# A change to a kernel

A Trainium2 kernel in raw Bass. Each change is traced through the code before it is run; then its result is given, and at the end why.

## The inputs

From the reference program:

~~~python
kernel_name = 'mk_gnn_preln_d1_gnn_r16_673c24'
~~~

The reference program's inputs, by name, type and shape:

~~~text
x: float32 [1024, 512]
src: int32 [16384]
dst: int32 [16384]
L0_gnn_cond: float32 [16, 256, 512]
L0_gnn_bn_w: float32 [512]
L0_gnn_bn_b: float32 [512]
L0_gnn_gcn_in_w: float32 [512, 512]
L0_gnn_gcn_in_b: float32 [512]
L0_gnn_gcn_out_w: float32 [512, 512]
L0_gnn_gcn_out_b: float32 [512]
L0_gnn_Wq: float32 [4, 512, 512]
L0_gnn_Wk: float32 [4, 512, 512]
L0_gnn_Wv: float32 [4, 512, 512]
L0_gnn_Wo: float32 [4, 512, 512]
L0_gnn_ln2_w: float32 [4, 512]
L0_gnn_ln2_b: float32 [4, 512]
L0_gnn_ln3_w: float32 [4, 512]
L0_gnn_ln3_b: float32 [4, 512]
L0_gnn_geglu_w: float32 [4, 512, 4096]
L0_gnn_geglu_b: float32 [4, 4096]
L0_gnn_ffo_w: float32 [4, 2048, 512]
L0_gnn_ffo_b: float32 [4, 512]
~~~

## The kernel

This version passes the check below. Parts that the changes do not touch are left out, as marked.

~~~python
import concourse.bass as bass
from concourse import mybir
from contextlib import ExitStack
def gnn_preln_kernel(
    nc: bass.Bass,
    x: bass.AP,
    src: bass.AP,
    dst: bass.AP,
    condT: bass.AP,
    pieces: bass.AP,
    cols: bass.AP,
    rows: bass.AP,
    out: bass.AP,
):
# ... lines 15 to 22 left out
    P = 128
    N, D = x.shape
    NT, KC = N // P, D // P
# ... lines 26 to 28 left out
    E = src.shape[0] * src.shape[1]
    CHUNKS = E // P
    HALF = N // 2
# ... lines 32 to 34 left out
    PIECES = 4 * MG
    FIRST_PIECES = 10
    COL = {"bn_w": 0, "bn_b": 4, "ln2_w": 8, "ln2_b": 24, "ln3_w": 40, "ln3_b": 56, "geglu_b": 72}
    EPS = 1e-5
    FLUSHES = 3
# ... lines 40 to 47 stand in the diff
    Q_SCALE = 0.125
    assert NT == GROUPS and L * 32 == 128 and FLUSH * FLUSHES == CHUNKS + NT - 1 and CHUNKS == P
    assert MID_LOW == MID_HIGH
    assert P * SHIFT * MINUS == -(MID_LOW + DIGIT * MID_HIGH) and FLUSH * P + 1 <= 2 * MID_LOW + 1
    assert (FLUSH * P + 1) * DIGIT - DIGIT * MID_HIGH - MID_LOW < 2.0 ** 24 and MID_LOW + DIGIT * MID_HIGH < 2.0 ** 24
    with ExitStack() as ctx:
        def sb(name, shape, dt, where=ctx):
            return where.enter_context(nc.sbuf_tensor(name, shape, dt))
        def sem(name):
            return ctx.enter_context(nc.semaphore(name))
# ... lines 58 to 76 left out
        x_stats = sb("x_stats", [P, NT, 6], f32)
        x_mv = sb("x_mv", [P, NT, 2], f32)
# ... lines 79 to 98 left out
        (h,), (oh_s, oh_d, iota0, iota1, shift, minus, before, ones16, ind, ge, per_col, need_row), (_, raw0) = overlay(
            [("h", [P, NT, D], f32)],
            [("oh_s", [P, RING, P], f16), ("oh_d", [P, RING, HALF], f16), ("iota0", [P, SLOTS + 1], f16),
             ("iota1", [P, HALF], f16), ("shift", [P, HALF], f16), ("minus", [P, P], f16),
# ... lines 103 to 105 left out
        (w_hi,), (_, dig_h, xs_a) = overlay(
            [("w_hi", [P, 4, KC, D], f32r)],
            [("over_wq_hi", [P, KC, D], f32), ("dig_h", [P, NT, HALF], f32), ("xs_a", [P, NT // 2, D], f32)])
        (w_lo,), (_, dig_l, xs_b) = overlay(
            [("w_lo", [P, 4, KC, D], f32r)],
            [("over_wq_lo", [P, KC, D], f32), ("dig_l", [P, NT, HALF], f32), ("xs_b", [P, NT // 2, D], f32)])
        (at_hi,), cond, xT3 = overlay(
            [("at_hi", [P, NT, N], f32r)],
            [(f"cond{s}_{part}", [P, KC, 2 * M], f32r) for s in range(2) for part in ("hi", "lo")],
            [(f"xT3{s}_{part}", [P, KC, HALF], f32r) for s in range(2) for part in ("hi", "lo")])
# ... lines 116 to 122 left out
        (x0T,), (oh_s2, oh_d2), (at16,), (xs_2,), (kT_hi, kT_lo, pT), (wf_hi, wf_lo) = overlay(
            [("x0T", [P, KC, N], f32)],
            [("oh_s2", [P, RING, P], f16), ("oh_d2", [P, RING, HALF], f16)],
# ... lines 126 to 130 left out
        (d_low, d_high), (xs_hi,), (at16b,), (pe_, pn, q_sb, z2, xT2_hi, xT2_lo), (f0_hi, f0_lo) = overlay(
            [("d_low", [P, CHUNKS, 32], f16), ("d_high", [P, 32, CHUNKS], f16)],
# ... lines 133 to 141 left out
        (ends_i, low_i, pay, d5, chunk, lane, srt, bank_i), (qbd_hi, qbd_lo), (gel, ff) = overlay(
            [("ends_i", [P, 2, CHUNKS], i32), ("low_i", [P, CHUNKS], i32), ("pay", [P, 2, CHUNKS], f32),
             ("d5", [P, 2, CHUNKS], f16), ("chunk", [P, CHUNKS], f32),
             ("lane", [P, CHUNKS], f32), ("srt", [P, 4, SLOTS], f32), ("bank_i", [P, SLOTS], i32)],
# ... lines 146 to 151 left out
        strip = ind[:, :, :].rearrange("p b n -> p (b n)")[:, 0:HALF + 3 * P]
        one_of = [ind[:, 3, :], ind[:, 7, :]]
        upto = dig_l[:, 0, :].bitcast(f16).rearrange("p (b n) -> p b n", n=P)
        d5_i = dig_l[:, 1, 0:2 * CHUNKS].bitcast(i32).rearrange("p (a n) -> p a n", a=2)
        blk_i = dig_l[:, 2, 0:CHUNKS].bitcast(i32)
# ... lines 157 to 176 left out
        def low_of(t):
            return dig_l[:, t, 0:HALF // 2].bitcast(i16)
        def low_sum(t):
            return counts[:, t, 0:HALF // 2].bitcast(i16)
# ... lines 181 to 187 left out
        pos, chunk_up = ps[:, 7, 0:CHUNKS], ps[:, 7, CHUNKS:2 * CHUNKS]
# ... lines 189 to 197 left out
        ends_ok, ind_ok, d5_ok, pay_ok = sem("ends_ok"), sem("ind_ok"), sem("d5_ok"), sem("pay_ok")
        col_mm, col_ok, upto_ok, n_mm, need_ok = (sem("col_mm"), sem("col_ok"), sem("upto_ok"), sem("n_mm"),
                                                  sem("need_ok"))
        strip_ok, a_acc = sem("strip_ok"), sem("a_acc")
# ... lines 202 to 212 stand in the diff
        a_digit, a_low, a_dec = sem("a_digit"), sem("a_low"), sem("a_dec")
        xs_lo_odd, agg_half = sem("xs_lo_odd"), sem("agg_half")
        deg_mm, deg_ok, dinv_ok = sem("deg_mm"), sem("deg_ok"), sem("dinv_ok")
        g_mm, xs_ok, xs_hi_ok, xs_lo_ok, agg_mm, gcn_ok = (
            sem("g_mm"), sem("xs_ok"), sem("xs_hi_ok"), sem("xs_lo_ok"), sem("agg_mm"), sem("gcn_ok"))
        hT_mm = sem("hT_mm")
        w_hi_ok, w_ok = sem("w_hi_ok"), sem("w_ok")
# ... lines 220 to 244 left out
        def attn_place(part, which, half):
            return (w_hi, w_lo)[part][:, which, 2 * half:2 * half + 2, :].rearrange("p k n -> p (k n)")
        def up_place(part, a, r):
            return (wg_hi, wg_lo)[part][:, a, 2 * r:2 * r + 2].rearrange("p k v n -> p (k v n)")
        def mlp_place(part, j, a, s):
            if s == 0:
                return (wf_hi, wf_lo)[part][:, a].rearrange("p c n -> p (c n)")
            if s == 3 or (isinstance(j, int) and 2 * j + a == MG - 1):
                return attn_place(part, j, a)
            return up_place(part, 1 - a, s - 1)
        @block.sync
        def _(sp):
            sp.dma_start(ends_i[:, 0, :], src).then_inc(ends_in, 16)
            sp.dma_start(ends_i[:, 1, :], dst).then_inc(ends_in, 16)
            for half in range(2):
                r = slice(half * NT // 2, (half + 1) * NT // 2)
                sp.dma_start(x1[:, r, :], x.rearrange("(t p) d -> p t d", p=P)[:, r, :]).then_inc(x_in[half], 16)
            sp.dma_start(cols_sb[:, :], cols).then_inc(cols_in, 16)
            sp.dma_start(bias_row[:, :], rows[0:1, :].partition_broadcast(P)).then_inc(row_in, 16)
            def piece(n, slot, first=False):
                if not first:
                    sp.wait_ge(w_ok, n - 1)
# ... lines 267 to 273 left out
            sp.wait_ge(oh_used, CHUNKS + FLUSH * FLUSHES)
# ... lines 275 to 282 left out
            sp.wait_ge(w_ok, FIRST_PIECES)
# ... lines 284 to 290 left out
            with sp.Fori(0, L) as l:
# ... lines 292 to 295 left out
                with sp.Fori(0, MG // 2) as j:
                    for a in range(2):
                        for r in range(4):
                            n = FIRST_PIECES + PIECES * l + 8 * j + 4 * a + r
                            sp.wait_ge(w_ok, n - 1)
# ... lines 301 to 303 left out
                sp.wait_ge(w_ok, FIRST_PIECES + PIECES * l + PIECES)
# ... lines 305 to 309 left out
            sp.wait_ge(w_ok, FIRST_PIECES + PIECES * L)
            for half, buf in enumerate((xs_a, xs_b)):
                r = slice(half * NT // 2, (half + 1) * NT // 2)
                sp.dma_start(buf[:, :, :], x.rearrange("(t p) d -> p t d", p=P)[:, r, :])\
                  .then_inc(res_in[half], 16)
            for t in range(NT):
                sp.wait_ge(res_ok, t + 1)
# ... lines 317 to 321 left out
        def _(pool):
# ... lines 323 to 330 left out
            pool.iota(iota0[:, :], pattern=[[1, SLOTS + 1]], base=0, channel_multiplier=0,
# ... lines 332 to 334 left out
            pool.iota(iota1[:, :], pattern=[[1, HALF]], base=1, channel_multiplier=0,
# ... lines 336 to 339 left out
                wait_apart(pool, ln, 2 * k + 2)
                pool.tensor_scalar(veps[:, :], mv[:, 1:2], EPS, None, ALU.add).then_inc(rs, 1)
                pool.wait_ge(rs, 2 * k + 1)
                pool.tensor_tensor(rstd[:, :], veps[:, :], mhalf[:, 0:1], ALU.pow).then_inc(rs, 1)
# ... lines 344 to 357 stand in the diff
                pool.tensor_scalar(x_veps[:, part], x_mv[:, part, 1], EPS, None, ALU.add).then_inc(x_rs, 1)
                pool.wait_ge(x_rs, 4 * half + 1)
                pool.tensor_tensor(x_rstd[:, part], x_veps[:, part], mhalf[:, part], ALU.pow).then_inc(x_rs, 1)
                pool.wait_ge(x_rs, 4 * half + 2)
# ... lines 362 to 367 stand in the diff
            pool.tensor_tensor(x_veps[:, KC:2 * KC], x_veps[:, 0:KC], mhalf[:, 0:KC], ALU.pow).then_inc(b_rs, 1)
            pool.wait_ge(deg_ok, 1)
            pool.tensor_tensor(dinv[:, :], deg[:, :], mhalf[:, :], ALU.pow).then_inc(dinv_ok, 1)
            def zero_q():
                pool.memset(bits(qbd_hi[:, :, :, :]), 0.0).then_inc(qb_zero, 1)
                pool.memset(bits(qbd_lo[:, :, :, :]), 0.0).then_inc(qb_zero, 1)
            def xs_split(use, step):
                for t in range(0, NT, step):
                    pool.wait_ge(xs_hi_ok, NT * use + t + 1)
                    pool.tensor_tensor(xs_lo[:, t, :], xs_of(use, t), bits(xs_hi[:, t, :]), ALU.subtract)\
# ... lines 378 to 381 left out
            with pool.Fori(0, L) as l:
                norm0 = 2 * NT * l
                def x2_low(g):
                    pool.wait_ge(x2_hi_ok, GROUPS * l + g + 1)
                    pool.tensor_tensor(xT2_lo[:, :, :].rearrange("p k n -> p (k n)"), full[:, 0, :],
                                       bits(xT2_hi[:, :, :].rearrange("p k n -> p (k n)")),
                                       ALU.subtract).then_inc(x2_ok, 1)
# ... lines 389 to 394 left out
                def x3_low(t):
                    r = slice(t % 4 * P, (t % 4 + 1) * P)
                    pool.wait_ge(x3_hi_ok, NT * l + t + 1)
                    for ks in (slice(0, 2), slice(2, KC)):
                        last = pool.tensor_tensor(xT3_lo[t // 4][:, ks, r],
                                                  full[:, t % 2, :].rearrange("p (k n) -> p k n", n=P)[:, ks, :],
                                                  bits(xT3_hi[t // 4][:, ks, r]), ALU.subtract)
                    last.then_inc(x3_ok, 1)
                def f_low(j, a, s):
                    half, c = s // 2, s % 2
                    pool.wait_ge(f_hi_ok, 32 * l + 8 * j + 4 * a + s + 1)
                    pool.tensor_tensor(f_lo[a][:, c, half * HALF:(half + 1) * HALF], ff[:, s % 2, :],
                                       bits(f_hi[a][:, c, half * HALF:(half + 1) * HALF]),
                                       ALU.subtract).then_inc(f_ok, 1)
                def weights_low(j, a, s):
                    w_low(FIRST_PIECES + PIECES * l + 8 * j + 4 * a + 2 + s, s % 2,
# ... lines 411 to 437 left out
            for t in range(NT):
                pool.wait_ge(y_hi, KC + t + 1)
                pool.tensor_tensor(yT_lo[:, :, t * P:(t + 1) * P],
                                   full[:, t % 2, :].rearrange("p (k n) -> p k n", n=P),
                                   bits(yT_hi[:, :, t * P:(t + 1) * P]), ALU.subtract).then_inc(y_lo, 1)
            xs_split(1, 2)
        @block.scalar
        def _(act):
            def w_high(n, slot, place):
                wait_apart(act, stage_in[slot], 8 * n + (16 if slot == 0 else 8))
                act.activation(place, stage[:, slot, :], ACT.Copy).then_inc(w_hi_ok, 1)
            def cond_high(n, slot, part, raw):
                act.activation(cond_hi[slot][:, 2 * part:2 * part + 2, :].rearrange("p k n -> p (k n)"), raw[:, part, :],
                               ACT.Copy).then_inc(c_hi, 1)
            act.wait_ge(col_mm, 1)
            act.activation(per_col[:, :], ps[:, 0, 0:NT], ACT.Copy).then_inc(col_ok, 1)
            act.activation(deg[:, :], ps[:, 0, 0:NT], ACT.Copy).then_inc(col_ok, 1)
# ... lines 455 to 460 left out
            act.activation(need[0:NT, :], ps[0:NT, 1, 0:1], ACT.Copy, scale=1.0 / P, bias=(P - 1) / 2 / P)\
                .then_inc(need_ok, 1)
            act.wait_ge(need_ok, 1)
            act.activation(need[0:NT, :], need[0:NT, :], ACT.Copy, bias=ROUND).then_inc(need_ok, 1)
# ... lines 465 to 474 stand in the diff
                               bias=x_nm[:, t:t + 1]).then_inc(x0_ok, 1)
            def x0T_of(t):
                act.wait_ge(x0_mm, t + 1)
                act.activation(x0T[:, :, t * P:(t + 1) * P],
                               ps[:, 4 + t % 4, :].rearrange("p (k n) -> p k n", n=P), ACT.Relu)\
                    .then_inc(x0T_ok, 1)
            def y_high(k):
                act.wait_ge(bn_ok, 3)
                act.activation(yT_hi[:, k, :], x0T[:, k, :], ACT.Identity, scale=bn[:, k:k + 1],
                               bias=bn[:, KC + k:KC + k + 1]).then_inc(y_hi, 1)
            def y_by_scalar(k):
                act.activation(y_place(k), x0T[:, k, :], ACT.Identity, scale=bn[:, k:k + 1],
                               bias=bn[:, KC + k:KC + k + 1]).then_inc(y_far, 1)
            def xs_high(use, t):
                act.wait_ge(xs_ok, NT * use + t + 1)
                act.activation(xs_hi[:, t, :], xs_of(use, t), ACT.Copy).then_inc(xs_hi_ok, 1)
            def xs_of_g(t):
                act.wait_ge(g_mm, t + 1)
                act.activation(xs_of(0, t), ps[:, 4 + t % 4, :], ACT.Identity, scale=dinv[:, t:t + 1])\
                    .then_inc(xs_ok, 1)
                xs_high(0, t)
            def sign(c):
                if c >= RING:
                    act.wait_ge(oh_used, c - RING + 1)
# ... lines 499 to 525 stand in the diff
                    if f == 2:
                        act.wait_ge(a_acc, 2 * t + 2)
                    act.activation(place[t], ps[:, t, :], ACT.Copy, bias=ROUND, scale=1 / DIGIT).then_inc(a_digit, 1)
                def high(t):
                    act.wait_ge(a_dec, t + 1)
                    act.activation(at_hi[:, t, :], at16[:, t, :], ACT.Copy, bias=FLUSHES * MID_LOW)\
                        .then_inc(a_hi, 1)
                act.wait_ge(oh_used, CHUNKS + FLUSH * (f + 1))
# ... lines 534 to 540 left out
            def code_square(j):
                if j >= 2 * RING:
                    act.wait_ge(oh_used, CHUNKS + j - 2 * RING + 1)
                act.activation(ring_of(j)[0][:, j % RING, :], iota0[:, 0:P], ACT.Square, bias=minus_of[:, j:j + 1])\
                    .then_inc(square_ok, 1)
            def code_weigh(j):
                place = ring_of(j)[0][:, j % RING, :]
                act.wait_ge(square_ok, codes_by_scalar(j))
                act.activation(place, place, ACT.Relu, scale=-DIGIT, bias=srt[:, 2, j:j + 1])\
                    .then_inc(code_ok, 1)
            act.wait_ge(srt_ok, 9)
            for f in range(FLUSHES):
                coded = [j for j in range(FLUSH * f, FLUSH * (f + 1)) if coded_by_scalar(j)]
                code_square(coded[0])
                for j, ahead in zip(coded, coded[1:]):
                    code_square(ahead)
                    code_weigh(j)
                    if f == 1 and j == coded[len(coded) // 2]:
                        for n in range(2, 4):
                            w_high(n, n % 2, attn_place(0, 0, n % 2))
# ... lines 561 to 563 left out
            for n in range(4, FIRST_PIECES):
                w_high(n, n % 2, attn_place(0, (n - 2) // 2, n % 2))
# ... lines 566 to 571 left out
            with act.Fori(0, L) as l:
                def raw_here(n):
                    wait_apart(act, raw_in, 16 * GROUPS * l + 16 * n + 16)
                def v_high(u, mc, slot, bank=V_BANK):
                    act.wait_ge(v_mm, u + 1)
                    act.activation(v_hi[:, slot, mc, :], ps[:, bank, :], ACT.Copy).then_inc(v_hi_ok, 1)
                def k_high(u):
                    act.wait_ge(k_mm, u + 1)
                    act.activation(kT_hi[:, :], ps[:, K_BANK, :], ACT.Copy).then_inc(k_hi_ok, 1)
                def x2_high(g):
                    act.wait_ge(full2_ok, g + 1)
                    act.activation(xT2_hi[:, :, :].rearrange("p k n -> p (k n)"), full[:, 0, :], ACT.Copy)\
                        .then_inc(x2_hi_ok, 1)
                def q_copy(g):
                    act.wait_ge(q_mm, g + 1)
                    act.activation(q_sb[:, :], ps[:, Y_BANK, :], ACT.Copy, scale=Q_SCALE).then_inc(q_ok, 1)
                def q_high(g):
                    act.wait_ge(qt_mm, g + 1)
                    for e in range(2):
                        r = slice(64 * e, 64 * e + 64)
                        last = act.activation(
                            qbd_hi[r, :, :, r],
                            ps[r, X_BANK, :].rearrange("d (p b n) -> d p b n", p=PAIRS, b=2), ACT.Copy)
                    last.then_inc(qb_hi_ok, 1)
                def o_high(g):
                    act.wait_ge(o_part_ok, 2 + PAIRS * g + PAIRS)
                    act.activation(oT_hi[:, :, :], o_full[:, :, :], ACT.Copy).then_inc(o_hi_ok, 1)
                def x3_high(t):
                    act.wait_ge(t3_mm, NT * l + t + 1)
                    wait_apart(act, x3_ok, NT * l + t + 1)
                    for k in range(KC):
                        last = act.activation(full[:, t % 2, k * P:(k + 1) * P],
                                              ps[:, T3_BANK[t], k * P:(k + 1) * P], ACT.Identity,
                                              scale=cols_sb[:, bass.ds(COL["ln3_w"] + KC * l + k, 1)],
                                              bias=cols_sb[:, bass.ds(COL["ln3_b"] + KC * l + k, 1)])
                    last.then_inc(full3_ok, 1)
                    act.wait_ge(full3_ok, NT * l + t + 1)
                    act.activation(xT3_hi[t // 4][:, :, t % 4 * P:(t % 4 + 1) * P],
                                   full[:, t % 2, :].rearrange("p (k n) -> p k n", n=P), ACT.Copy)\
                        .then_inc(x3_hi_ok, 1)
                def up_high(r):
                    w_high(FIRST_PIECES + PIECES * l + r, r, up_place(0, 0, r))
                def unit(u, g, p, par, last=False, first=False, opens_last=False):
                    if first:
# ... lines 616 to 618 left out
                    for b in range(2):
                        e = act.activation(pe_[:, b, :], ps[:, S_BANK, b * M:(b + 1) * M], ACT.Exp,
                                           bias=nmx[:, b:b + 1], accum_out=rsum[:, b:b + 1])
                    e.then_inc(exp_ok, 1)
                    if not (first or last and p == 3):
# ... lines 624 to 632 left out
                    if p == 0 and not first:
# ... lines 634 to 641 left out
                    act.activation(pT[:, :, 0, :], ps[:, T_BANK, :].rearrange("p (c n) -> p c n", n=P),
                                   ACT.Copy)\
# ... lines 644 to 683 left out
                def gelu(j, a, s, weights=True):
                    b = COL["geglu_b"] + 32 * l + 16 + 4 * j + 2 * a + s % 2
                    wait_apart(act, u_mm, 32 * l + 8 * j + 4 * a + s + 1)
                    act.activation(gel[:, s % 2, :], ps[:, step_bank(j, a, s, 1), :], ACT.Gelu,
                                   bias=cols_sb[:, bass.ds(b, 1)]).then_inc(gel_ok, 1)
                    if weights:
                        w_high(FIRST_PIECES + PIECES * l + 8 * j + 4 * a + 2 + s, s % 2, mlp_place(0, j, a, s))
                def f_high(j, a, s):
                    half, c = s // 2, s % 2
                    act.wait_ge(ff_ok, 32 * l + 8 * j + 4 * a + s + 1)
                    act.activation(f_hi[a][:, c, half * HALF:(half + 1) * HALF], ff[:, s % 2, :], ACT.Copy)\
# ... lines 695 to 717 left out
            act.wait_ge(w_ok, FIRST_PIECES + PIECES * L)
            act.wait_ge(c_lo, 2 * GROUPS * L + 2)
            for t in range(NT):
                act.wait_ge(bnf_ok, 2 + t + 1)
                act.activation(yT_hi[:, :, t * P:(t + 1) * P],
                               full[:, t % 2, :].rearrange("p (k n) -> p k n", n=P), ACT.Copy)\
                    .then_inc(y_hi, 1)
            act.wait_ge(at_in, 16)
            for t in range(NT):
                act.activation(at_hi[:, t, :], at16b[:, t, :], ACT.Copy, bias=FLUSHES * MID_LOW)\
# ... lines 728 to 733 left out
            for t in range(NT):
                act.wait_ge(res_in[t // (NT // 2)], 16)
                act.activation(z_end(t), x_end(t), ACT.Identity, scale=x_rstd[:, t:t + 1], bias=x_nm[:, t:t + 1])\
                    .then_inc(x_end_ok, 1)
        @block.vector
        def _(dve):
            dve.sem_inc(o_part_ok, 2)
            dve.sem_inc(h_att, 1)
            def norm_stats(k, parts):
                for n, part in enumerate(parts):
                    st = dve.bn_stats(stats[:, n, :], part)
                st.then_inc(ln, 1)
                wait_apart(dve, ln, 2 * k + 1)
                dve.bn_aggr(mv[:, :], stats[:, 0:len(parts), :].rearrange("p a s -> p (a s)"))\
# ... lines 748 to 762 left out
            for b in range(NT):
                last = dve.tensor_scalar(ind[:, b, :], blk_i, float(b), None, ALU.is_equal)
            last.then_inc(ind_ok, 1)
            dve.wait_ge(ends_ok, 4)
            dve.tensor_copy(d5[:, :, :], d5_i).then_inc(d5_ok, 1)
            dve.tensor_scalar(pay_half[:, :, 1], ends_i[:, 1, :], 1.0, -0.5, ALU.add, ALU.mult).then_inc(pay_ok, 1)
            dve.tensor_scalar(pay_half[:, :, 0], low_i[:, :], -0.5, None, ALU.mult).then_inc(pay_ok, 1)
            dve.tensor_scalar(lane_of, iota1[:, 0:P], P + 0.5, None, ALU.subtract).then_inc(pay_ok, 1)
            def x_stats_of(half):
                tiles = range(half * NT // 2, (half + 1) * NT // 2)
                dve.wait_ge(x_in[half], 16)
                if half:
                    dve.wait_ge(x_ln, NT)
                for t in tiles:
                    dve.bn_stats(x_stats[:, t, :], x1[:, t, :]).then_inc(x_ln, 1)
                dve.wait_ge(x_ln, NT * half + NT // 2)
                for t in tiles:
                    dve.bn_aggr(x_mv[:, t, :], x_stats[:, t, :]).then_inc(x_ln, 1)
            x_stats_of(0)
            dve.wait_ge(start_mm, 1)
            dve.tensor_scalar(start_c[:, :], ps[:, 1, NT:2 * NT], float(P), (P - 1) / 2, ALU.mult, ALU.subtract)\
# ... lines 784 to 790 left out
            last.then_inc(pos_ok, 1)
            dve.wait_ge(pos_ok, 1)
            dve.tensor_reduce(pos, pos_in.rearrange("p b c -> p c b"), AX.X, ALU.add).then_inc(pos_ok, 1)
            dve.wait_ge(pos_ok, 2)
            dve.tensor_scalar(chunk_up, pos, 1.0 / P, ROUND, ALU.mult, ALU.add).then_inc(pos_ok, 1)
            dve.wait_ge(pos_ok, 3)
            dve.tensor_scalar(chunk[:, :], chunk_up, ROUND, 0.5, ALU.subtract, ALU.add).then_inc(pos_ok, 1)
            dve.wait_ge(pos_ok, 4)
            dve.scalar_tensor_tensor(lane[:, :], chunk[:, :], -float(P), pos, ALU.mult, ALU.add).then_inc(pos_ok, 1)
            def strips():
                dve.memset(strip[:, 0:3 * P], 0.0).then_inc(strip_ok, 1)
                dve.tensor_scalar(strip[:, 3 * P:], iota1[:, :], index[:, 0:1], None, ALU.is_equal).then_inc(strip_ok, 1)
                dve.tensor_scalar(one_of[1], iota1[:, 0:P], index[:, 0:1], DIGIT, ALU.is_equal, ALU.mult)\
                    .then_inc(strip_ok, 1)
            def z1_by_vector(t):
# ... lines 806 to 821 stand in the diff
                sc, sh = bn[:, 0:KC], bn[:, KC:2 * KC]
                dve.tensor_tensor(sc, x_veps[:, KC:2 * KC], cols_sb[:, COL["bn_w"]:COL["bn_w"] + KC], ALU.mult)\
                    .then_inc(bn_ok, 1)
                dve.wait_ge(bn_ok, 1)
                dve.tensor_tensor(sh, x_mv[:, 0:KC, 0], sc, ALU.mult).then_inc(bn_ok, 1)
                dve.wait_ge(bn_ok, 2)
                dve.tensor_tensor(sh, cols_sb[:, COL["bn_b"]:COL["bn_b"] + KC], sh, ALU.subtract).then_inc(bn_ok, 1)
            def scatter(c):
                if c >= RING:
                    dve.wait_ge(oh_used, c - RING + 1)
                dve.tensor_scalar(oh_d[:, c % RING, 2 * P:4 * P].bitcast(f32), lane_of, lane[:, c:c + 1],
                                  pay_word[:, c:c + 1], ALU.is_equal, ALU.mult).then_inc(oh_ok, 1)
            def cond_low(n, slot, part, raw):
                wait_apart(dve, c_hi, 2 * n + part + 1)
                place = slice(2 * part, 2 * part + 2)
                dve.tensor_tensor(cond_lo[slot][:, place, :].rearrange("p k n -> p (k n)"), raw[:, part, :],
                                  bits(cond_hi[slot][:, place, :].rearrange("p k n -> p (k n)")), ALU.subtract)\
                    .then_inc(c_lo, 1)
            def xs_low(t):
                dve.wait_ge(xs_hi_ok, t + 1)
                dve.tensor_tensor(xs_lo[:, t, :], xs_of(0, t), bits(xs_hi[:, t, :]), ALU.subtract).then_inc(xs_lo_ok, 1)
            def first_w_low(n):
                dve.wait_ge(w_hi_ok, n + 1)
# ... lines 845 to 855 stand in the diff
                    .then_inc(bnf_ok, 1)
            def y_low(k):
                if k < 2:
                    dve.wait_ge(bnf_ok, k + 1)
                else:
# ... lines 861 to 893 stand in the diff
                    last.then_inc(deg_ok, 1)
                if c == 40:
                    strips()
                    dve.tensor_scalar(ge[0:NT, :], iota0[0:NT, 0:SLOTS], first_c[0:NT, 0:1], None, ALU.is_ge)\
                        .then_inc(ge_ok, 1)
                if c == 64:
# ... lines 900 to 907 stand in the diff
            dve.tensor_copy(to, ps[:, 0, 0:SLOTS]).then_inc(srt_ok, 1)
            dve.tensor_copy(of, ps[:, 1, 0:SLOTS]).then_inc(srt_ok, 1)
            dve.wait_ge(srt_ok, 2)
            dve.tensor_tensor(to_1, ps[:, 0, 1:SLOTS + 1], to, ALU.subtract).then_inc(srt_ok, 1)
            dve.tensor_tensor(of, ps[:, 1, 1:SLOTS + 1], of, ALU.subtract).then_inc(srt_ok, 1)
            dve.wait_ge(srt_ok, 4)
            dve.tensor_scalar(upper, to_1, HALF + 1.0, None, ALU.is_ge).then_inc(srt_ok, 1)
            dve.tensor_scalar(w, to_1, 1.0, None, ALU.is_ge).then_inc(srt_ok, 1)
            dve.wait_ge(srt_ok, 6)
            dve.scalar_tensor_tensor(to, upper, -float(HALF), to_1, ALU.mult, ALU.add).then_inc(srt_ok, 1)
# ... lines 918 to 920 left out
            def one_hots(j):
                n, slot = CHUNKS + j, j % RING
# ... lines 923 to 925 left out
                if not coded_by_scalar(j):
                    dve.tensor_scalar(s_place[:, slot, :], iota0[:, 0:P], of[:, j:j + 1], w[:, j:j + 1],
                                      ALU.is_equal, ALU.mult)
                dve.tensor_scalar(d_place[:, slot, :], iota1[:, :], to[:, j:j + 1], None, ALU.is_equal)\
                    .then_inc(oh_ok, 1)
            def take_low(f, t):
                dve.wait_ge(a_digit, NT * f + t + 1)
                if f == 0:
                    dve.scalar_tensor_tensor(low_sum(t), digit(counts[:, t, HALF:N]), -DIGIT, ps[:, t, :],
# ... lines 935 to 938 left out
            def add_middle(t):
                low, high = low_sum(t), counts[:, t, HALF:N]
# ... lines 941 to 943 left out
            def at_low(t, use=0):
                dve.wait_ge(a_hi, NT * use + t + 1)
                dve.scalar_tensor_tensor(at_lo[:, t, :], (at16, at16b)[use][:, t, :], FLUSHES * MID_LOW,
                                         bits(at_hi[:, t, :]), ALU.add, ALU.subtract).then_inc(a_lo, 1)
            def add_last(t):
                low, high = slice(0, HALF), slice(HALF, N)
                dve.wait_ge(a_acc, 2 * t + 2)
                dve.tensor_tensor(at16[:, t, high], digit(dig_h[:, t, :]), counts[:, t, high], ALU.add)
                dve.wait_ge(a_low, NT * FLUSHES - NT + t + 1)
# ... lines 953 to 958 stand in the diff
                    for t in range(NT):
                        take_low(j // FLUSH - 1, t)
                    if j // FLUSH == 2:
                        for t in range(NT):
# ... lines 963 to 980 left out
            for n in range(4, FIRST_PIECES):
                first_w_low(n)
# ... lines 983 to 985 left out
            def gcn(use):
                if use:
                    for half in range(2):
                        for t in range(half * NT // 2, (half + 1) * NT // 2):
# ... lines 990 to 992 left out
                        for t in range(half * NT // 2 + 1, (half + 1) * NT // 2, 2):
                            dve.wait_ge(xs_hi_ok, NT * use + t + 1)
                            dve.tensor_tensor(xs_lo[:, t, :], xs_of(use, t), bits(xs_hi[:, t, :]), ALU.subtract)\
# ... lines 996 to 1000 left out
                for t in range(NT):
# ... lines 1002 to 1007 left out
                    if use:
                        dve.wait_ge(gcn_ok, NT + t + 1)
                        dve.wait_ge(x1_ok, t + 1)
                        dve.tensor_tensor(h[:, t, :], h[:, t, :], z_end(t), ALU.add).then_inc(res_ok, 1)
            def z2_of(g, k, place=z2):
                norm_wait(k)
                dve.tensor_scalar(place[:, :], h[:, g, :], mv[:, 0:1], rstd[:, 0:1],
                                  ALU.subtract, ALU.mult).then_inc(z2_ok, 1)
# ... lines 1016 to 1018 left out
            with dve.Fori(0, L) as l:
                norm0 = 2 * NT * l
                def v_low(u, mc, slot, bank=V_BANK):
                    dve.wait_ge(v_hi_ok, u + 1)
                    dve.tensor_tensor(v_lo[:, slot, mc, :], ps[:, bank, :], bits(v_hi[:, slot, mc, :]),
                                      ALU.subtract).then_inc(v_ok, 1)
                def k_low(u):
                    dve.wait_ge(k_hi_ok, u + 1)
                    dve.tensor_tensor(kT_lo[:, :], ps[:, K_BANK, :], bits(kT_hi[:, :]), ALU.subtract)\
# ... lines 1028 to 1036 left out
                def q_low(g):
                    dve.wait_ge(qb_hi_ok, g + 1)
                    for e in range(2):
                        r = slice(64 * e, 64 * e + 64)
                        last = dve.tensor_tensor(
                            qbd_lo[r, :, :, r], ps[r, X_BANK, :].rearrange("d (p b n) -> d p b n", p=PAIRS, b=2),
                            bits(qbd_hi[r, :, :, r]), ALU.subtract)
# ... lines 1044 to 1052 left out
                def o_low(g):
                    dve.wait_ge(o_hi_ok, g + 1)
                    dve.tensor_tensor(oT_lo[:, :, :], o_full[:, :, :], bits(oT_hi[:, :, :]), ALU.subtract)\
# ... lines 1056 to 1067 left out
                def unit(u, g, p, par, last=False, first=False, t=0):
                    ln2 = p == 0 and not (isinstance(t, int) and t == GROUPS - 1)
                    ln3 = p == 1 and not (isinstance(t, int) and t == 0)
                    if first:
                        k_low(u + 1)
                    softmax(u)
                    if not (first or last and p == 3):
                        k_low(u + 1)
                    if ln2:
                        norm_stats(norm0 + (1 if first else 2 * t), [h[:, t + 1, :]])
# ... lines 1078 to 1081 left out
                    if not first:
# ... lines 1083 to 1112 left out
                def z3_of(g, k):
                    norm_wait(k)
                    dve.tensor_scalar(z3[:, g, :], h[:, g, :], mv[:, 0:1], rstd[:, 0:1],
                                      ALU.subtract, ALU.mult).then_inc(z3_ok, 1)
# ... lines 1117 to 1121 left out
                def up_low(r):
                    n = FIRST_PIECES + PIECES * l + r
                    wait_apart(dve, w_hi_ok, n + 1)
                    dve.tensor_tensor(up_place(1, 0, r), stage[:, r, :], bits(up_place(0, 0, r)), ALU.subtract)\
                        .then_inc(w_ok, 1)
                def x2_low(g):
                    dve.wait_ge(x2_hi_ok, g + 1)
                    dve.tensor_tensor(xT2_lo[:, :, :].rearrange("p k n -> p (k n)"), full[:, 0, :],
                                      bits(xT2_hi[:, :, :].rearrange("p k n -> p (k n)")),
                                      ALU.subtract).then_inc(x2_ok, 1)
                def x3_low(t):
# ... lines 1133 to 1135 left out
                    dve.tensor_tensor(xT3_lo[t // 4][:, :, r], full[:, t % 2, :].rearrange("p (k n) -> p k n", n=P),
                                      bits(xT3_hi[t // 4][:, :, r]), ALU.subtract).then_inc(x3_ok, 1)
# ... lines 1138 to 1161 left out
                unit(UNITS * l, GROUPS * l, 0, 0, first=True)
# ... lines 1163 to 1221 left out
        def _(pe):
            def product(bank, steps, first=True, last=True):
                n = len(steps)
                for i, (l_hi, l_lo, r_hi, r_lo) in enumerate(steps):
                    pe.matmul(bank, l_hi, r_hi, start=(first and i == 0), stop=False)
                    pe.matmul(bank, l_hi, r_lo, start=False, stop=False)
                    end = pe.matmul(bank, l_lo, r_hi, start=False, stop=(last and i == n - 1))
                return end
# ... lines 1230 to 1234 left out
            def x_transpose(t):
                if t < 4:
                    pe.wait_ge(x0_ok, t + 1)
                else:
                    pe.wait_ge(x0_far, t - 3)
                    pe.wait_ge(x0T_ok, t - 3)
                for k in range(KC):
                    last = pe.transpose(ps[:, 4 + t % 4, k * P:(k + 1) * P], z1[:, t, k * P:(k + 1) * P], ident[:, :])
                last.then_inc(x0_mm, 1)
# ... lines 1244 to 1247 left out
            for half in range(2):
                part = slice(4 * half, 4 * half + 4)
                pe.matmul(ps[:, 2 + half, :], before[:, :], ind[:, part, :].rearrange("p b n -> p (b n)"),
                          start=True, stop=False)
                last = pe.matmul(ps[:, 2 + half, :], ones16[:, :], upto[:, part, :].rearrange("p b n -> p (b n)"),
# ... lines 1253 to 1255 left out
            pe.matmul(ps[:, 1, NT:2 * NT], need_row[0:NT, :], before[0:NT, 0:NT], start=True, stop=True)
            pe.matmul(ps[0:NT, 1, 2 * NT:2 * NT + 1], before[0:NT, 0:NT], need_row[0:NT, 0:1], start=True, stop=True)\
                .then_inc(start_mm, 1)
            def g_product(t, bank):
# ... lines 1260 to 1265 stand in the diff
                codes = halves(oh_d[:, c % RING, 2 * P:4 * P])
                for a in range(2):
# ... lines 1268 to 1285 stand in the diff
                        .then_inc(ge_mm, 1)
                if c in range(G_FIRST, G_FIRST + G_STEP * NT, G_STEP):
                    t = (c - G_FIRST) // G_STEP
                    if t == 0:
                        pe.wait_ge(y_lo, KC)
                        pe.wait_ge(w_ok, 2)
                        pe.wait_ge(x0T_ok, NT)
# ... lines 1293 to 1295 left out
            def open_sums(f):
                for t in range(NT):
# ... lines 1298 to 1300 left out
                    if f == 0:
                        at = 3 * P - t % 4 * P
                        pe.matmul(ps[:, t, :], one_of[t // 4], strip[:, at:at + HALF], start=False, stop=True)
# ... lines 1304 to 1309 left out
            for j in range(FLUSH * FLUSHES):
                if j % FLUSH == 0:
                    open_sums(j // FLUSH)
                if j % RING == 0:
                    _, at = nc.values_load_multi_w_load_instructions(
                        bank_i[0:1, j:j + RING], engines=[mybir.EngineType.PE], min_val=0, max_val=N // P * HALF - HALF,
                        skip_runtime_bounds_check_because="a count of blocks, 1 to 8, times 512 less 512")
                n, slot = CHUNKS + j, j % RING
# ... lines 1318 to 1321 left out
                pe.matmul(sums[:, bass.ds(at[j % RING], HALF)], s_place[:, slot, :], d_place[:, slot, :],
                          start=False, stop=False, skip_group_check=True).then_inc(oh_used, 1)
            def aggregate(use):
                def one(s, t):
                    r = slice(t * P, (t + 1) * P)
                    return product(ps[:, t, :], [(at_hi[:, s, r], at_lo[:, s, r], xs_hi[:, s, :], xs_lo[:, s, :])],
                                   first=(s == 0), last=(s == NT - 1))
# ... lines 1329 to 1356 left out
            with pe.Fori(0, L) as l:
# ... lines 1358 to 1402 left out
                def t2(g, place=z2):
                    pe.wait_ge(z2_ok, g + 1)
                    for k in range(KC):
                        last = pe.transpose(ps[:, X_BANK, k * P:(k + 1) * P], place[:, k * P:(k + 1) * P], ident[:, :])
                    last.then_inc(t2_mm, 1)
                def q_product(g, first=False):
                    pe.wait_ge(x2_ok, g + 1)
                    if not first:
# ... lines 1411 to 1430 left out
                def mlp_product(j, a, s, v, r=slice(0, HALF)):
                    half, c = s // 2, s % 2
# ... lines 1433 to 1439 left out
                def unit(u, g, p, par, last=False, first=False, opens_last=False, group0=False):
# ... lines 1441 to 1448 left out
                    if p == 3 and last:
                        pe.wait_ge(w_ok, FIRST_PIECES + PIECES * l + 2)
# ... lines 1451 to 1489 left out
                pe.wait_ge(w_ok, PIECES * l + FIRST_PIECES)
# ... lines 1491 to 1510 left out
                def mlp_up(j, a):
                    pe.wait_ge(w_ok, FIRST_PIECES + PIECES * l + 8 * j + 4 * a + 1)
                    for s in range(4):
                        mlp_step(j, a, s)
                def mlp_down(j, a, first=False):
                    pe.wait_ge(w_ok, FIRST_PIECES + PIECES * l + 8 * j + 4 * a + 3)
# ... lines 1517 to 1526 left out
                mlp_product(0, 0, 0, 1, slice(2 * P, HALF)).then_inc(u_mm, 1)
# ... lines 1528 to 1538 left out
                mlp_product(0, 0, 2, 1, slice(2 * P, HALF)).then_inc(u_mm, 1)
# ... lines 1540 to 1553 left out
            pe.wait_ge(w_ok, FIRST_PIECES + PIECES * L)
# ... lines 1555 to 1562 left out
    P, L = 128, a["Wq"].shape[0]
# ... lines 1564 to 1595 left out
~~~

## The check

Each version is built for the chip and then run in the instruction-level simulator with its race detector on. The run must end, and the outputs must be finite and agree with the reference within bounds. A version can fail by a data race, a semaphore race, a deadlock, NaN or inf, wrong values, a read of memory that it has not written, or a refusal by the build. The simulator fills memory that was never written with NaN and refuses most reads of bytes that still belong to an earlier tile.

## Change 1, to the kernel above

~~~diff
--- before.py
+++ after.py
@@ -40,8 +40,7 @@
     FLUSH = (CHUNKS + NT - 1) // FLUSHES
     SLOTS = CHUNKS + NT
     RING = 8
-    HIGH_BY_POOL = 12
-    G_FIRST, G_STEP = 23, 12
+    G_FIRST, G_STEP = 15, 14
     DIGIT, MID_LOW, MID_HIGH = 5776.0, 2880.0, 2880.0
     SHIFT, MINUS = 545.0, -238.5
     ROUND = 1.5 * 2.0 ** 23
@@ -202,11 +201,11 @@
         start_mm, start_ok, rank_mm, pos_ok = sem("start_mm"), sem("start_ok"), sem("rank_mm"), sem("pos_ok")
         code_ok, square_ok = sem("code_ok"), sem("square_ok")
         ge_ok, ge_mm, bank_ok, srt_ok = sem("ge_ok"), sem("ge_mm"), sem("bank_ok"), sem("srt_ok")
-        d_apart_ok, d_oh_ok, b_ln, b_rs = sem("d_apart_ok"), sem("d_oh_ok"), sem("b_ln"), sem("b_rs")
+        d_apart_ok, d_low_ok, d_oh_ok, b_ln, b_rs = sem("d_apart_ok"), sem("d_low_ok"), sem("d_oh_ok"), sem("b_ln"), sem("b_rs")
         ln = sem("ln")
         rs = sem("rs")
         x_ln, x_rs, x1_ok, x_end_ok = sem("x_ln"), sem("x_rs"), sem("x1_ok"), sem("x_end_ok")
-        x0_ok, x0_far, d_rest_ok, res_ok, x0_mm, x0T_ok = sem("x0_ok"), sem("x0_far"), sem("d_rest_ok"), sem("res_ok"), sem("x0_mm"), sem("x0T_ok")
+        x0_ok, x0_far, res_ok, x0_mm, x0T_ok = sem("x0_ok"), sem("x0_far"), sem("res_ok"), sem("x0_mm"), sem("x0T_ok")
         bn_ok, bnf_ok, y_far, y_hi, y_lo = sem("bn_ok"), sem("y_far"), sem("bnf_ok"), sem("y_hi"), sem("y_lo")
         c_hi, c_lo = sem("c_hi"), sem("c_lo")
         oh_ok, sign_ok, oh_used, a_hi, a_lo = sem("oh_ok"), sem("sign_ok"), sem("oh_used"), sem("a_hi"), sem("a_lo")
@@ -344,14 +343,11 @@
             def w_low(n, slot, hi, lo):
                 pool.wait_ge(w_hi_ok, n + 1)
                 pool.tensor_tensor(lo, stage[:, slot, :], bits(hi), ALU.subtract).then_inc(w_ok, 1)
-            def d_apart(which, out, n):
-                pool.tensor_tensor(out, d5[:, which, :].unsqueeze(2).broadcast_to([P, CHUNKS, n]),
-                                   iota0[:, 0:n].unsqueeze(1).broadcast_to([P, CHUNKS, n]),
-                                   ALU.subtract).then_inc(d_apart_ok, 1)
             pool.wait_ge(d5_ok, 1)
             pool.wait_ge(iota_ok, 1)
-            d_apart(0, d_low[:, :, :], 32)
-            d_apart(1, d_high[:, 0:HIGH_BY_POOL, :].rearrange("p v c -> p c v"), HIGH_BY_POOL)
+            pool.tensor_tensor(d_low[:, :, :], d5[:, 0, :].unsqueeze(2).broadcast_to([P, CHUNKS, 32]),
+                               iota0[:, 0:32].unsqueeze(1).broadcast_to([P, CHUNKS, 32]),
+                               ALU.subtract).then_inc(d_low_ok, 1)
             for half in range(2):
                 part = slice(half * NT // 2, (half + 1) * NT // 2)
                 pool.wait_ge(x_ln, NT * half + NT)
@@ -362,6 +358,8 @@
                 pool.tensor_tensor(x_nm[:, part], x_mv[:, part, 0], x_rstd[:, part], ALU.mult).then_inc(x_rs, 1)
                 pool.wait_ge(x_rs, 4 * half + 3)
                 pool.tensor_scalar(x_nm[:, part], x_nm[:, part], -1.0, None, ALU.mult).then_inc(x_rs, 1)
+                if half == 0:
+                    w_low(0, 0, attn_place(1, 0, 0), attn_place(0, 0, 0))
             pool.wait_ge(b_ln, 2 * KC)
             pool.tensor_scalar(x_veps[:, 0:KC], x_mv[:, 0:KC, 1], EPS, None, ALU.add).then_inc(b_rs, 1)
             pool.wait_ge(b_rs, 1)
@@ -465,10 +463,12 @@
             act.wait_ge(need_ok, 2)
             act.activation(need_row[0:NT, :], need[0:NT, 0:1].broadcast_to([NT, P]), ACT.Copy, bias=-ROUND)\
                 .then_inc(need_ok, 1)
+            def d_apart(first, end):
+                for v in range(first, end):
+                    last = act.activation(d_high[:, v, :], d5[:, 1, :], ACT.Copy, bias=-float(v))
+                last.then_inc(d_apart_ok, 1)
             act.wait_ge(d5_ok, 1)
-            for v in range(HIGH_BY_POOL, 32):
-                last = act.activation(d_high[:, v, :], d5[:, 1, :], ACT.Copy, bias=-float(v))
-            last.then_inc(d_rest_ok, 1)
+            d_apart(0, 20)
             def z1_of(t):
                 act.wait_ge(x_rs, 4)
                 act.activation(z1[:, t, :], x1[:, t, :], ACT.Identity, scale=x_rstd[:, t:t + 1],
@@ -499,27 +499,32 @@
                 act.activation(oh_d[:, c % RING, 0:SLOTS + 1], iota0[:, :], ACT.Sign, scale=-1.0,
                                bias=chunk[:, c:c + 1])\
                     .then_inc(sign_ok, 1)
+            def signs(first, end):
+                for c in range(first, end):
+                    sign(c)
+            for n in range(2):
+                w_high(n, n, attn_place(0, 0, n))
+            for t in range(4):
+                z1_of(t)
             act.wait_ge(iota_ok, 1)
             act.wait_ge(pos_ok, 4)
-            for c in range(CHUNKS):
-                sign(c)
-                if c == 3:
-                    for t in range(4):
-                        z1_of(t)
-                if 7 <= c < 15:
-                    x0T_of(c - 7)
-                if c in (10, 16):
-                    w_high(c // 16, c // 16, attn_place(0, 0, c // 16))
-                if c == 18:
-                    for k in range(KC):
-                        if k >= 2:
-                            y_by_scalar(k)
-                        y_high(k)
-                if c in range(G_FIRST + 8, G_FIRST + 8 + G_STEP * NT, G_STEP):
-                    t = (c - G_FIRST - 8) // G_STEP
-                    if t == 0:
-                        act.wait_ge(dinv_ok, 1)
-                    xs_of_g(t)
+            signs(0, 8)
+            for t in range(4):
+                x0T_of(t)
+            d_apart(20, 32)
+            for t in range(4, NT):
+                x0T_of(t)
+            signs(8, G_FIRST + 1)
+            for k in range(KC):
+                if k >= 2:
+                    y_by_scalar(k)
+                y_high(k)
+            for t in range(NT):
+                first = G_FIRST + 1 + G_STEP * t
+                signs(first, min(first + G_STEP, CHUNKS))
+                if t == 0:
+                    act.wait_ge(dinv_ok, 1)
+                xs_of_g(t)
             def a_digits(f):
                 place = [counts[:, t, HALF:N] if f == 0 else dig_h[:, t, :] for t in range(NT)]
                 def cut_at(t):
@@ -806,16 +811,16 @@
                 dve.wait_ge(x_rs, 8)
                 dve.tensor_scalar(z1[:, t, :], x1[:, t, :], x_rstd[:, t:t + 1], x_nm[:, t:t + 1], ALU.mult, ALU.add)\
                     .then_inc(x0_far, 1)
-            def batch_stats():
-                dve.wait_ge(x0T_ok, NT)
+            def batch_stats(half):
+                dve.wait_ge(x0T_ok, NT // 2 * (half + 1))
                 for k in range(KC):
-                    for half in range(2):
-                        last = dve.bn_stats(x_stats[:, 2 * k + half, :], x0T[:, k, half * HALF:(half + 1) * HALF])
-                    last.then_inc(b_ln, 1)
-                dve.wait_ge(b_ln, KC)
-                for k in range(KC):
-                    dve.bn_aggr(x_mv[:, k, :], x_stats[:, 2 * k:2 * k + 2, :].rearrange("p a s -> p (a s)"))\
-                        .then_inc(b_ln, 1)
+                    last = dve.bn_stats(x_stats[:, 2 * k + half, :], x0T[:, k, half * HALF:(half + 1) * HALF])
+                last.then_inc(b_ln, KC // 2)
+                if half:
+                    dve.wait_ge(b_ln, KC)
+                    for k in range(KC):
+                        dve.bn_aggr(x_mv[:, k, :], x_stats[:, 2 * k:2 * k + 2, :].rearrange("p a s -> p (a s)"))\
+                            .then_inc(b_ln, 1)
             def batch_scale():
                 dve.wait_ge(b_rs, 2)
                 dve.wait_ge(cols_in, 16)
@@ -845,11 +850,12 @@
                 which = max(n - 2, 0) // 2
                 dve.tensor_tensor(attn_place(1, which, n % 2), stage[:, n % 2, :], bits(attn_place(0, which, n % 2)),
                                   ALU.subtract).then_inc(w_ok, 1)
-            def d_equal(place, n):
-                dve.wait_ge(d_apart_ok, n)
-                if n == 2:
-                    dve.wait_ge(d_rest_ok, 1)
-                dve.tensor_scalar(place, place, 0.0, None, ALU.is_equal).then_inc(d_oh_ok, 1)
+            def low_equal():
+                dve.wait_ge(d_low_ok, 1)
+                dve.tensor_scalar(d_low[:, :, :], d_low[:, :, :], 0.0, None, ALU.is_equal).then_inc(d_oh_ok, 1)
+            def high_equal():
+                dve.wait_ge(d_apart_ok, 2)
+                dve.tensor_scalar(d_high[:, :, :], d_high[:, :, :], 0.0, None, ALU.is_equal).then_inc(d_oh_ok, 1)
             def y_of(k):
                 dve.wait_ge(bn_ok, 3)
                 dve.tensor_scalar(y_place(k), x0T[:, k, :], bn[:, k:k + 1], bn[:, KC + k:KC + k + 1], ALU.mult, ALU.add)\
@@ -861,33 +867,31 @@
                     dve.wait_ge(y_far, k - 1)
                 dve.wait_ge(y_hi, k + 1)
                 dve.tensor_tensor(yT_lo[:, k, :], y_place(k), bits(yT_hi[:, k, :]), ALU.subtract).then_inc(y_lo, 1)
+            def scatters(first, end):
+                for c in range(first, end):
+                    scatter(c)
+            x_stats_of(1)
             dve.wait_ge(pay_ok, 3)
             dve.wait_ge(pos_ok, 5)
-            for c in range(CHUNKS):
+            scatters(0, 8)
+            for t in range(4, NT):
+                z1_by_vector(t)
+            low_equal()
+            batch_stats(0)
+            scatters(8, 11)
+            batch_stats(1)
+            dve.wait_ge(w_ok, 1)
+            first_w_low(1)
+            high_equal()
+            scatters(11, G_FIRST + 1)
+            batch_scale()
+            for k in range(2):
+                y_of(k)
+            for k in range(KC):
+                y_low(k)
+            for c in range(G_FIRST + 1, CHUNKS):
                 scatter(c)
-                if c == 1:
-                    x_stats_of(1)
-                if c == 8:
-                    for t in range(4, NT):
-                        z1_by_vector(t)
-                if c == 11:
-                    d_equal(d_low[:, :, :], 1)
-                if c == 13:
-                    first_w_low(0)
-                if c == 14:
-                    batch_stats()
-                if c == 16:
-                    d_equal(d_high[:, :, :], 2)
-                if c == 18:
-                    batch_scale()
-                    y_of(0)
-                    y_of(1)
-                    y_low(0)
-                if c == 19:
-                    first_w_low(1)
-                if 20 <= c < 23:
-                    y_low(c - 19)
-                if c == 26:
+                if c == G_FIRST + 6:
                     dve.wait_ge(deg_mm, 1)
                     for q in range(4):
                         last = dve.tensor_scalar(deg[32 * q:32 * q + 32, :], ps[0:32, 2, q:32:4], 1.0, None, ALU.add)
@@ -900,8 +904,8 @@
                     dve.wait_ge(ge_mm, 1)
                     dve.tensor_scalar(bank_i[0:1, :], ps[0:1, 3, 0:SLOTS], float(HALF), -float(HALF),
                                       ALU.mult, ALU.add).then_inc(bank_ok, 1)
-                if c in range(G_FIRST + 13, G_FIRST + 13 + G_STEP * NT, G_STEP):
-                    xs_low((c - G_FIRST - 13) // G_STEP)
+                if c in range(G_FIRST + G_STEP + 4, CHUNKS, G_STEP):
+                    xs_low((c - G_FIRST - G_STEP - 4) // G_STEP)
             to, of, w, upper = (srt[:, n, :] for n in range(4))
             to_1 = pay[:, :, :].rearrange("p a c -> p (a c)")[:, 0:SLOTS]
             dve.wait_ge(oh_used, CHUNKS)
@@ -953,6 +957,8 @@
                 dve.tensor_tensor(at16[:, t, low], low_of(t), low_sum(t), ALU.add).then_inc(a_dec, 1)
             for j in range(FLUSH * FLUSHES):
                 one_hots(j)
+                if j == 1:
+                    xs_low(NT - 1)
                 if j in (80, 83):
                     first_w_low(2 + (j - 80) // 3)
                 if j >= FLUSH and j % FLUSH == 2 * RING - 1:
@@ -1260,6 +1266,10 @@
                 r = slice(t * P, (t + 1) * P)
                 product(ps[:, bank, :], [(yT_hi[:, k, r], yT_lo[:, k, r], w_hi[:, 0, k, :], w_lo[:, 0, k, :])
                                          for k in range(KC)]).then_inc(g_mm, 1)
+            for t in range(4):
+                if t == 3:
+                    pe.wait_ge(pos_ok, 5)
+                x_transpose(t)
             for c in range(CHUNKS):
                 pe.wait_ge(sign_ok, c + 1)
                 pe.wait_ge(oh_ok, c + 1)
@@ -1268,18 +1278,15 @@
                     last = pe.matmul(ps[:, a, 0:SLOTS + 1], codes[:, :, 1 - a], oh_d[:, c % RING, 0:SLOTS + 1],
                                      start=(c == 0), stop=(c == CHUNKS - 1))
                 last.then_inc(oh_used, 1)
-                if 4 <= c < 8:
-                    x_transpose(c - 4)
-                if 9 <= c < 13:
-                    x_transpose(c - 5)
-                if 18 <= c < 22:
-                    if c == 18:
-                        pe.wait_ge(d_oh_ok, 2)
-                    for e in range(32 * (c - 18), 32 * (c - 17)):
+                if c == 7:
+                    for t in range(4, NT):
+                        x_transpose(t)
+                if c == G_FIRST:
+                    pe.wait_ge(d_oh_ok, 2)
+                    for e in range(CHUNKS):
                         last = pe.matmul(ps[0:32, 2, 0:32], d_low[:, e, :], d_high[:, :, e], start=(e == 0),
                                          stop=(e == CHUNKS - 1))
-                    if c == 21:
-                        last.then_inc(deg_mm, 1)
+                    last.then_inc(deg_mm, 1)
                 if c == 48:
                     pe.wait_ge(ge_ok, 1)
                     pe.matmul(ps[0:1, 3, 0:SLOTS], ones16[0:NT, 0:1], ge[0:NT, :], start=True, stop=True)\
~~~

### Trace

1. Hunks in order.
 - Constants: `HIGH_BY_POOL` goes; `G_FIRST, G_STEP = 15, 14`.
 - Semaphores: `d_low_ok` is added, `d_rest_ok` removed.
 - Pool: makes only `d_low`; gains `w_low(0, ...)` after x statistics half 0.
 - Scalar: makes all 32 rows of `d_high` in two parts, moves `w_high(0..1)` and `z1_of(0..3)` before the signs, and regroups signs, `x0T_of`, y and xs.
 - Vector: `batch_stats` is split by half with `b_ln` steps of 2; scatters are regrouped; `xs_low` is retimed, with `xs_low(NT - 1)` moved to j == 1.
 - Tensor: transposes 0..3 run before the chunk loop, 4..7 at c == 7, and the degree product all at c == 15. Banks 2 and 4..7 are touched.

2. Counts. `CHUNKS` = 128, and `NT, KC = N // P, D // P` gives KC = 4, NT = 8. Signs: 0..7, 8..15, then first = 16 + 14t: t=0 covers 16..29, t=3 covers 58..71, t=7 covers 114..127. All 128 are issued once. Scatters: 0..7, 8..10, 11..15, 16..127, also once each. `g_product` runs at c = 15, 29, ..., 113, eight times. `xs_low` runs at c = 33, 47, 61, 75, 89, 103, 117 for t = 0..6, and t = 7 at j == 1. Eight in all, so `xs_lo_ok` reaches its old total.

3. Does the start deadlock? Tensor needs `x0_ok` 1..4 for the first transposes. Scalar issues `z1_of` after `x_rs` 4, which Pool gives before its `w_low(0)`. That `w_low` waits `w_hi_ok` 1, from `w_high(0)`, which waits only for the stage DMA, and piece 0 can take the `first` path. `x_transpose(3)` waits `pos_ok` 5, a Vector chain that needs the scalar's `need_row`, issued earlier. No cycle here.

4. Middle. Tensor reaches c = 7 with sign 8 and scatter 8, both free of ring waits. Then `x_transpose(4)` wants `x0_far` 1 and `x0T_ok` 1. Vector runs `z1_by_vector` right after `scatters(0, 8)`, under `x_rs` 8. Scalar runs `x0T_of(0..3)` after signs 0..7. Next `x0T_of(4..7)` gets `x0_mm` 5..8. `batch_stats(1)` waits `x0T_ok` 8, which those meet. Scatters 8..10 wait `oh_used` 1..3 and scatter 15 waits `oh_used` 8, posted by c = 7. Progress holds.

5. At c = 15 Tensor waits `d_oh_ok` 2, then `y_lo` 4 and `w_ok` 2. Vector's `low_equal` and `high_equal` come before scatter 15; `batch_scale`, `y_of`, `y_low` come before scatter 16. Scalar's `y_high` needs `bn_ok` 3 and follows sign 15. Nobody needs chunk 16 first. Then sign 29 waits `oh_used` 22, reached after `g_product(0)`. `xs_of_g(0)` waits `dinv_ok`, from `deg_ok`, from Vector at c == 21, which waits `deg_mm` from c = 15. The last, `xs_of_g(7)`, waits `g_mm` 8 from c = 113 and follows sign 127. `xs_low(6)` at c = 117 needs `xs_of_g(6)`, issued after sign 113, with `g_mm` 7 from c = 99. No loop closes on itself.

6. `b_ln`: `last.then_inc(b_ln, KC // 2)` gives 2, then 4; `dve.wait_ge(b_ln, KC)` needs both; four aggregates bring 8, met by Pool's `2 * KC`. Only the last of each four carries the increment; the Trainium skill states VectorE is strict FIFO, so the earlier three precede it. Overwriting `x_stats` after the x aggregates: `z1_by_vector` waited `x_rs` 8, which follows Pool's `x_ln` 16. An increment of 2 on an engine instruction is new in the printed lines. Bass words say compute semaphores can increment by 1; a larger value is not shown refused.

7. `w_ok` now has two early producers. Pool's `w_low(0)` posts 1; Vector has `dve.wait_ge(w_ok, 1)` before `first_w_low(1)`, so 2 comes strictly after. SP's piece 2 waits `w_ok` 1, meaning stage slot 0 was read by Pool, and by Scalar before that. `attn_place(1, 0, 0)` lies in `w_lo[:, 0]`, the `over_wq_lo` part, clear of `dig_l`, where `upto` and `d5_i` live. The same holds for `w_hi[:, 0]` against `dig_h`.

8. Degree factors: `d_apart(0, 20)` and `d_apart(20, 32)` each post `d_apart_ok`, and `high_equal` waits 2, so all 32 rows are written. `d_low_ok` covers Pool's half. `d_oh_ok` 2 orders both for Tensor. `ACT.Copy` with float bias on f16 SBUF is the form the old rows 12..31 used. `xs_hi` overlays these tiles, but its first write follows `dinv_ok`, hence `deg_mm`. No surviving wait names `d_rest_ok`.

9. PSUM banks 4..7 before the loop. Bank 7 holds `pos` and `chunk_up`; the last reader of `pos` is the `lane` operation, posting `pos_ok` 5, and `if t == 3` waits for it. Banks 4..6: would `pos_in` lie there? Its definition is left out. The printed ranking products write banks 2 and 3, and nothing printed places an earlier user in 4..6. `ident` is needed earlier too; its writer is left out. If Pool makes it in its opening lines, `x_rs` 4 follows on the same queue.

10. `z1_of` now precedes the `pos_ok` 4 wait, so z1's bytes are written earlier; z1's allocation is left out. Its operand `x1` is covered by `x_rs` 4, after `x_ln`. `y_by_scalar(2)` carries no wait of its own, but `y_high(0)` before it waits `bn_ok` 3.

11. Bank 7 at the end. `xs_of_g(7)` formerly preceded sign 127, so Tensor's `sign_ok` 128 ordered it before `open_sums(0)` writes `ps[:, 7, :]`. Now it follows sign 127. Only a wait among lines 1298 to 1300 or 1304 to 1309 could order the read, and six lines stand between `open_sums` and the `for j` loop. `xs_low(7)` at j == 1 does not do so for the t = 7 opening. This place stays undecided by printed lines.

12. `xs_low(7)` at j == 1 waits `xs_hi_ok` 8; Scalar reaches that right after its signs, before `srt_ok` 9, so no wait on Vector's later work arises.

13. Weighing: every printed count, ring and semaphore chain closes, and no wrong value or hang appears. The riskiest new access with a visible guard is `x_transpose(3)` into bank 7, closed by `pe.wait_ge(pos_ok, 5)`. The remaining exposure is a data race: at `open_sums(0)` against `xs_of_g(7)`, or in an unseen placement of `pos_in` or z1. The forecast is a pass, with a race as the likeliest alternative.

Verdict before the run: it passes the check (chance of passing: 70 in 100).

### Result

The version read memory that it had not written, or went out of bounds.

~~~text
RuntimeError: Attempt to read data for sbuf tensor w_lo (id: 55) accessed memory that's uninitialized
~~~

## Trying a fix

The message names a read of `w_lo` bytes that nothing has written. The helper is `w_low(n, slot, hi, lo)`: it writes `lo` with `stage[:, slot, :]` minus `bits(hi)`. The change's new Pool call passes `attn_place(1, 0, 0)` as `hi` and `attn_place(0, 0, 0)` as `lo`. Since `attn_place` picks `(w_hi, w_lo)[part]`, Pool reads `w_lo[:, 0, 0:2, :]` before its first write and would overwrite the high half that Scalar's `w_high(0, ...)` made. The wait for `w_hi_ok` 1 covers only `w_hi`. The repair has to pass part 0 as `hi` and part 1 as `lo`. The call is the place for it, because the signature fits the helper's body. Vector's `first_w_low` and `up_low` already write part 1 and read part 0.

~~~diff
--- before.py
+++ after.py
@@ -360,5 +360,5 @@
                 pool.tensor_scalar(x_nm[:, part], x_nm[:, part], -1.0, None, ALU.mult).then_inc(x_rs, 1)
                 if half == 0:
-                    w_low(0, 0, attn_place(1, 0, 0), attn_place(0, 0, 0))
+                    w_low(0, 0, attn_place(0, 0, 0), attn_place(1, 0, 0))
             pool.wait_ge(b_ln, 2 * KC)
             pool.tensor_scalar(x_veps[:, 0:KC], x_mv[:, 0:KC, 1], EPS, None, ALU.add).then_inc(b_rs, 1)
~~~

Pool now reads the `w_hi` half that `w_hi_ok` 1 announces and writes the matching `w_lo` half before posting `w_ok` 1; Vector adds the other half, so `w_ok` 2 covers all that `g_product` reads. No count or space changes. The remaining risk is a fault that the early stop hid, chiefly `open_sums(0)` writing bank 7 while `xs_of_g(7)` reads it, which only left-out lines could order. A pass is more likely. Chance of passing: 77 in 100.

The patched version passed the check.

The run confirms that passing part 0 as `hi` and part 1 as `lo` cures the fault. The patch adds no wait and gives up no part of the change; the printed lines show no second call with the same slip. One sentence before the run was too wide: `w_ok` 2 covers only the weights that `g_product` reads, and `pe.wait_ge(y_lo, KC)` covers `yT_hi` and `yT_lo`. The forecast's doubt about bank 7 rested on left-out lines; the simulator reported no race there, and the patched version was not run on a chip.

## Why change 1 failed

The deciding rule, that unwritten memory may as a rule not be read, comes from the check. Before the change, Vector's `first_w_low(0)` kept the rule by reading part 0 and writing part 1. A chip would be harmed too (not run): by the code the high half would become stage minus leftover bytes and the low half would stay unfilled, so `g_product` would use wrong weights.

The trace in hindsight. Step 7 failed. It checked who posts `w_ok` and that "`attn_place(1, 0, 0)` lies in `w_lo[:, 0]`", clear of the overlay's other users, but never bound the call's arguments to the parameters. Step 3 likewise followed only the wait inside `w_low`. The signature, the `tensor_tensor` line and `(w_hi, w_lo)[part]` are all printed and show the reversal when read together; the removed call's helper, `first_w_low`, gives the right direction to compare with.

Step 13 therefore missed the access that failed: `x_transpose(3)`, which it singled out, is guarded. Its statement that "no wrong value or hang appears" was false as to values, and the race that it gave as the likeliest alternative is not what the run reported.

Steps 9 to 11 left open doubts about `pos_in`, `z1` and bank 7. Those orders are the same in the patched version, and its simulator run reported no race there; that settles nothing about a chip.

To carry over. When work moves to another engine through a different helper, bind each positional argument to its parameter and ask who wrote the buffer in the read slot. Correct waits and counts do not show that source and destination are the right way round.
